# A change to a kernel

A Trainium2 kernel in Tile for eight cores. Each change is traced through the code before it is run; then its result is given, and at the end why.

## The reference

~~~python
import numpy as np
import jax
import jax.numpy as jnp
def _softmax(x, axis=-1):
    return jax.nn.softmax(x, axis=axis)
def _gelu(x):
    return jax.nn.gelu(x, approximate=True)
def _silu(x):
    return jax.nn.silu(x)
def _sigmoid(x):
    return jax.nn.sigmoid(x)
def _layernorm(x, axis=-1, eps=1e-05):
    m = jnp.mean(x, axis=axis, keepdims=True)
    v = jnp.var(x, axis=axis, keepdims=True)
    return (x - m) / jnp.sqrt(v + eps)
def _scatter_add(tgt, idx, src, axis=0):
    return tgt.at[idx].add(src)
def _segment_sum(src, seg, n):
    return jax.ops.segment_sum(src, seg, n)
kernel_name = 'mk_seq_preln_d1_jaxref_r8_80a1b8'
def setup_float32(seed: int=0):
    np.random.seed(seed)
    _w = jnp.asarray
    def _L0_attn_setup():
        import jax, jax.numpy as jnp
        import numpy as np
        HEAD_NUM = 16
        key = jax.random.key(0)
        ks = jax.random.split(key, 9)
        B, S, D = (4, 256, 128)
        def xavier(k, shape):
            limit = jnp.sqrt(6.0 / (shape[0] + shape[1]))
            return jax.random.uniform(k, shape, jnp.float32, -limit, limit)
        return {'x': jax.random.normal(ks[0], (B, S, D), jnp.float32), 'Wq': xavier(ks[1], (D, D)), 'bq': jnp.zeros((D,), jnp.float32), 'Wk': xavier(ks[2], (D, D)), 'bk': jnp.zeros((D,), jnp.float32), 'Wv': xavier(ks[3], (D, D)), 'bv': jnp.zeros((D,), jnp.float32), 'Wo': xavier(ks[4], (D, D)), 'bo': jnp.zeros((D,), jnp.float32)}
    _L0_attn_in = _L0_attn_setup()
    def _L0_ffn_setup():
        import jax, jax.numpy as jnp
        import numpy as np
        B, S, D, F, E = (2, 256, 128, 512, 8)
        LN_EPS = 1e-05
        def _layer_norm(x, gamma, beta):
            mu = jnp.mean(x, axis=-1, keepdims=True)
            var = jnp.mean(jnp.square(x - mu), axis=-1, keepdims=True)
            return (x - mu) * jax.lax.rsqrt(var + LN_EPS) * gamma + beta
        key = jax.random.key(0)
        ks = jax.random.split(key, 8)
        def xavier(k, shape):
            fan_in, fan_out = (shape[-1], shape[-2])
            a = jnp.sqrt(6.0 / (fan_in + fan_out))
            return jax.random.uniform(k, shape, jnp.float32, -a, a)
        return {'tgt': jax.random.normal(ks[0], (B, S, D), jnp.float32), 'Wr': xavier(ks[1], (E, D)), 'br': jnp.zeros((E,), jnp.float32), 'W1': xavier(ks[2], (E, F, D)), 'b1': jnp.zeros((E, F), jnp.float32), 'W2': xavier(ks[3], (E, D, F)), 'b2': jnp.zeros((E, D), jnp.float32), 'gamma': jnp.ones((D,), jnp.float32), 'beta': jnp.zeros((D,), jnp.float32)}
    _L0_ffn_in = _L0_ffn_setup()
    _d = {'L0_attn_x': _L0_attn_in['x'], 'L0_attn_Wq': _L0_attn_in['Wq'], 'L0_attn_bq': _L0_attn_in['bq'], 'L0_attn_Wk': _L0_attn_in['Wk'], 'L0_attn_bk': _L0_attn_in['bk'], 'L0_attn_Wv': _L0_attn_in['Wv'], 'L0_attn_bv': _L0_attn_in['bv'], 'L0_attn_Wo': _L0_attn_in['Wo'], 'L0_attn_bo': _L0_attn_in['bo'], 'L0_ffn_Wr': _L0_ffn_in['Wr'], 'L0_ffn_br': _L0_ffn_in['br'], 'L0_ffn_W1': _L0_ffn_in['W1'], 'L0_ffn_b1': _L0_ffn_in['b1'], 'L0_ffn_W2': _L0_ffn_in['W2'], 'L0_ffn_b2': _L0_ffn_in['b2'], 'L0_ffn_gamma': _L0_ffn_in['gamma'], 'L0_ffn_beta': _L0_ffn_in['beta']}
    _x0 = _d['L0_attn_x']
    _d['L0_attn_x'] = jax.random.normal(jax.random.fold_in(jax.random.key(0), 1), (8, 512, 128), dtype=_x0.dtype)
    del _x0
    return _d
def reference_float32(L0_attn_x, L0_attn_Wq, L0_attn_bq, L0_attn_Wk, L0_attn_bk, L0_attn_Wv, L0_attn_bv, L0_attn_Wo, L0_attn_bo, L0_ffn_Wr, L0_ffn_br, L0_ffn_W1, L0_ffn_b1, L0_ffn_W2, L0_ffn_b2, L0_ffn_gamma, L0_ffn_beta):
    def _L0_attn_ref(x, Wq, bq, Wk, bk, Wv, bv, Wo, bo):
        import jax, jax.numpy as jnp
        import numpy as np
        HEAD_NUM = 16
        B, S, D = x.shape
        H = HEAD_NUM
        hd = D // H
        def proj(W, b):
            return (x @ W.T + b).reshape(B, S, H, hd).transpose(0, 2, 1, 3)
        Q, K, V = (proj(Wq, bq), proj(Wk, bk), proj(Wv, bv))
        scale = 1.0 / jnp.sqrt(jnp.float32(hd))
        scores = jnp.einsum('bhqd,bhkd->bhqk', Q, K) * scale
        attn = jax.nn.softmax(scores, axis=-1)
        out = jnp.einsum('bhqk,bhkd->bhqd', attn, V)
        out = out.transpose(0, 2, 1, 3).reshape(B, S, D)
        return out @ Wo.T + bo
    def _L0_ffn_ref(tgt, Wr, br, W1, b1, W2, b2, gamma, beta):
        import jax, jax.numpy as jnp
        import numpy as np
        B, S, D, F, E = (2, 256, 128, 512, 8)
        LN_EPS = 1e-05
        def _layer_norm(x, gamma, beta):
            mu = jnp.mean(x, axis=-1, keepdims=True)
            var = jnp.mean(jnp.square(x - mu), axis=-1, keepdims=True)
            return (x - mu) * jax.lax.rsqrt(var + LN_EPS) * gamma + beta
        logits = jnp.einsum('bsd,ed->bse', tgt, Wr) + br
        top_v, top_i = jax.lax.top_k(logits, 2)
        top_w = jax.nn.softmax(top_v, axis=-1)
        n_exp = logits.shape[-1]
        router_w = jnp.sum(jax.nn.one_hot(top_i, n_exp, dtype=top_w.dtype) * top_w[..., None], axis=-2)
        h = jnp.einsum('bsd,efd->bsef', tgt, W1) + b1
        h = jax.nn.relu(h)
        o = jnp.einsum('bsef,edf->bsed', h, W2) + b2
        tgt2 = jnp.einsum('bsed,bse->bsd', o, router_w)
        return _layer_norm(tgt + tgt2, gamma, beta)
    x = L0_attn_x
    x = x + _L0_attn_ref(_layernorm(x, axis=-1), L0_attn_Wq, L0_attn_bq, L0_attn_Wk, L0_attn_bk, L0_attn_Wv, L0_attn_bv, L0_attn_Wo, L0_attn_bo)
    x = x + _L0_ffn_ref(_layernorm(x, axis=-1), L0_ffn_Wr, L0_ffn_br, L0_ffn_W1, L0_ffn_b1, L0_ffn_W2, L0_ffn_b2, L0_ffn_gamma, L0_ffn_beta)
    return x
_drawn_inputs = setup_float32
def setup_float32(seed=0):
    import zlib
    import numpy as np
    out = dict(_drawn_inputs(seed))
    spreads = {'L0_attn_bq': (0.0, 0.478),
     'L0_attn_bk': (0.0, 0.8),
     'L0_attn_bv': (0.0, 0.1),
     'L0_attn_bo': (0.0, 0.1),
     'L0_ffn_br': (0.0, 0.1),
     'L0_ffn_b1': (0.0, 0.1),
     'L0_ffn_b2': (0.0, 0.1),
     'L0_ffn_gamma': (1.0, 0.2),
     'L0_ffn_beta': (0.0, 0.1)}
    factors = {}
    for name, (base, spread) in spreads.items():
        noise = np.random.default_rng([zlib.crc32(name.encode()), seed]).standard_normal(out[name].shape)
        drawn = base * np.exp(spread * noise) if base else spread * noise
        out[name] = jnp.asarray(drawn.astype(out[name].dtype))
    for name, factor in factors.items():
        out[name] = (out[name] * factor).astype(out[name].dtype)
    return out
def setup_inputs():
    return {k: jnp.asarray(v).astype(jnp.bfloat16) for k, v in setup_float32(0).items()}
def reference(**inputs):
    out = reference_float32(**{k: v.astype(jnp.float32) for k, v in inputs.items()})
    return jax.tree.map(lambda v: v.astype(jnp.bfloat16), out)
~~~

## The kernel

This version passes the check below.

~~~python
import contextlib
import ml_dtypes
import numpy as np
import concourse.bass as bass
import concourse.tile as tile
from concourse import mybir
F32 = mybir.dt.float32
BF = mybir.dt.bfloat16
I32 = mybir.dt.int32
U32 = mybir.dt.uint32
ALU = mybir.AluOpType
AF = mybir.ActivationFunctionType
AX = mybir.AxisListType
ET = mybir.EngineType
PSUM = bass.MemoryType.PSUM
SCALE = float(1.0 / np.sqrt(8.0))
EPS = 1e-5
SAFE = 60.0
def input_shard_spec():
    m = ("core_a", "core_b", "hbm")
    return {
        "L0_attn_x": (m, None, None),
        "L0_ffn_W1": (m, None, None),
        "L0_ffn_W2": (m, None, None),
        "L0_ffn_b1": (m, None),
    }
class Plan:
    CAPS = {"s": 3, "o": 3, "v": 2, "y": 1, "x": 8}
    QUEUES = ("PE", "ACT", "DVE", "POOL")
    def __init__(self, slots):
        self.slots, self.tasks = slots, []
    def add(self, eng, dur, fn, deps=(), prio=0, cat=None, nb=1, slot=None):
        engs = (eng,) if isinstance(eng, str) else eng
        durs = (dur,) if isinstance(dur, (int, float)) else dur
        t = dict(engs=engs, durs=durs, fn=fn, deps=list(deps), prio=prio, cat=cat, nb=nb, slot=slot, users=[], fin=None, eng=None, n=len(self.tasks))
        self.tasks.append(t)
        return t
    @staticmethod
    def lat(a, b):
        if a == b:
            return 0 if a == "PE" else 130
        return 200 if a == "PE" else 180 if b == "PE" else 140
    def released(self, holder):
        if holder is None:
            return 0
        if holder["fin"] is None or any(u["fin"] is None for u in holder["users"]):
            return None
        return max([holder["fin"]] + [u["fin"] + 180 for u in holder["users"]])
    def run(self):
        free = dict.fromkeys(self.QUEUES, 0)
        slots = {c: [] for c in self.slots}
        banks = [None] * 8
        todo = list(self.tasks)
        while todo:
            best = None
            for t in todo:
                if any(d["fin"] is None for d in t["deps"]):
                    continue
                at, pick = 0, []
                if t["slot"]:
                    h = slots[t["slot"]]
                    if len(h) >= self.slots[t["slot"]]:
                        at = self.released(h[-self.slots[t["slot"]]])
                        if at is None:
                            continue
                if t["cat"]:
                    known = sorted((r, i) for i, r in enumerate(map(self.released, banks)) if r is not None)
                    if len(known) < t["nb"]:
                        continue
                    pick = [i for _, i in known[:t["nb"]]]
                    at = max(at, known[t["nb"] - 1][0])
                    mine = [self.released(b) for b in banks if b and b["cat"] == t["cat"]]
                    cap = 6 if t["cat"] == "o" and not any(o["cat"] == "s" for o in todo) else self.CAPS[t["cat"]]
                    over = len(mine) + t["nb"] - cap
                    if over > 0:
                        rel = sorted(r for r in mine if r is not None)
                        if len(rel) < over:
                            continue
                        at = max(at, rel[over - 1])
                opt = None
                for e, d in zip(t["engs"], t["durs"]):
                    es = self.QUEUES if e == "ALL" else () if e == "NET" else (e,)
                    b = max([at] + [free[x] for x in es] + [w["fin"] + self.lat(w["eng"], e) for w in t["deps"]])
                    if opt is None or b + d < opt[1]:
                        opt = (b, b + d, e, es)
                key = (opt[0], t["prio"], t["n"])
                if best is None or key < best[0]:
                    best = (key, t, opt, pick)
            assert best is not None, [t["n"] for t in todo]
            _, t, (b, f, e, es), pick = best
            t["start"], t["fin"], t["eng"], t["banks"] = b, f, e, pick
            for x in es:
                free[x] = f
            for i in pick:
                banks[i] = t
            if t["slot"]:
                slots[t["slot"]].append(t)
            todo.remove(t)
        for t in sorted(self.tasks, key=lambda t: (t["start"], t["n"])):
            t["fn"](t)
def kernel(tc, ins, outs):
    nc = tc.nc
    out = outs[0]
    I = {k[3:]: v for k, v in ins.items()}
    x = I["attn_x"]
    V, G, A, T = nc.vector, nc.gpsimd, nc.scalar, nc.tensor
    tab = np.zeros((128, 280), np.float32)
    tab[:, 0:128] = np.eye(128)
    for p in range(128):
        tab[p, 128 + 8 * (p // 8):128 + 8 * (p // 8) + 8] = 1.0
        tab[p, 256 + p // 8] = 1.0
        tab[p, 272:280] = np.arange(8)
    tab_d = nc.inline_tensor(tab, name="tabd")
    idb_d = nc.inline_tensor(np.eye(128).astype(ml_dtypes.bfloat16), name="idbd")
    with contextlib.ExitStack() as st:
        cp = st.enter_context(tc.tile_pool(name="const", bufs=1))
        wk = st.enter_context(tc.tile_pool(name="work", bufs=4))
        wk3 = st.enter_context(tc.tile_pool(name="work3", bufs=4))
        wp = st.enter_context(tc.tile_pool(name="wprob", bufs=8))
        bank = st.enter_context(tc.tile_pool(name="bank", bufs=1, space=PSUM))
        B = [bank.tile([128, 512], F32, name=f"bank{i}") for i in range(8)]
        def view(i, shape=(128, 512), dt=F32):
            n = int(np.prod(shape[1:]))
            ap = B[i][:].bitcast(BF)[:, 0:n] if dt == BF else B[i][:, 0:n]
            return ap.rearrange("p (a b) -> p a b", b=shape[2]) if len(shape) == 3 else ap
        x_sb = cp.tile([128, 4, 128], BF, name="x_sb")
        nc.sync.dma_start(out=x_sb[:], in_=x[0].rearrange("(p c) d -> p c d", p=128))
        identb = cp.tile([128, 128], BF, name="identb")
        nc.scalar.dma_start(out=identb[:], in_=idb_d[:, :])
        wsm = cp.tile([128, 4, 128], BF, name="wsm")
        nc.sync.dma_start(out=wsm[:, 1, :], in_=I["attn_Wk"][:, :])
        nc.scalar.dma_start(out=wsm[:, 0, :], in_=I["attn_Wq"][:, :])
        A.preload_act_table_set("natural_log_exp_and_others")
        bqk = cp.tile([128, 2], BF, name="bqk")
        nc.gpsimd.dma_start(out=bqk[:, 1:2], in_=I["attn_bk"][:].rearrange("(p o) -> p o", o=1))
        nc.gpsimd.dma_start(out=bqk[:, 0:1], in_=I["attn_bq"][:].rearrange("(p o) -> p o", o=1))
        nc.sync.dma_start(out=wsm[:, 2, :], in_=I["attn_Wv"][:, :])
        cst = cp.tile([128, 280], F32, name="cst")
        nc.sync.dma_start(out=cst[:], in_=tab_d[:, :])
        W1s = cp.tile([128, 4, 128], BF, name="W1s")
        nc.sync.dma_start(out=W1s[:], in_=I["ffn_W1"][0].rearrange("(fi p) d -> p fi d", p=128))
        W2s = cp.tile([128, 512], BF, name="W2s")
        nc.sync.dma_start(out=W2s[:], in_=I["ffn_W2"][0])
        def bcast(name, ap, n):
            t = cp.tile([128, n], BF, name=name)
            nc.sync.dma_start(out=t[:], in_=ap.partition_broadcast(128))
            return t
        bvB = bcast("bvB", I["attn_bv"][:], 128)
        b1r = cp.tile([4, 128], BF, name="b1r")
        nc.sync.dma_start(out=b1r[:], in_=I["ffn_b1"][0].rearrange("(fi p) -> fi p", p=128))
        nc.sync.dma_start(out=wsm[:, 3, :], in_=I["attn_Wo"][:, :])
        wr = cp.tile([8, 128], BF, name="wr")
        nc.sync.dma_start(out=wr[:], in_=I["ffn_Wr"][:, :])
        br = cp.tile([8, 1], BF, name="br")
        nc.sync.dma_start(out=br[:], in_=I["ffn_br"][:].rearrange("(p o) -> p o", o=1))
        boB = bcast("boB", I["attn_bo"][:], 128)
        b2p = cp.tile([128, 128], BF, name="b2p")
        G.memset(b2p[:], 0.0)
        nc.sync.dma_start(out=b2p[0:8, :], in_=I["ffn_b2"][:, :])
        gammaB = bcast("gammaB", I["ffn_gamma"][:], 128)
        betaB = bcast("betaB", I["ffn_beta"][:], 128)
        identf = cst[:, 0:128]
        hmask = cst[:, 256:272]
        iota8 = cst[:, 272:280]
        warm = cp.tile([128, 512], BF, name="warm")
        V.memset(warm[:], 0.0)
        epst = cp.tile([128, 1], F32, name="epst")
        G.memset(epst[:], EPS)
        onesb = cp.tile([128, 128], BF, name="onesb")
        G.memset(onesb[:], 1.0)
        Va = cp.tile([128, 4, 16, 9], BF, name="Va")
        G.memset(Va[:], 1.0)
        mhalf = cp.tile([128, 1], F32, name="mhalf")
        G.memset(mhalf[:], -0.5)
        econst = cp.tile([128, 1], F32, name="econst")
        G.memset(econst[:], float(np.e))
        xas, rbps = [], []
        for i in range(4):
            t = cp.tile([128, 128], F32, name=f"xa{i}")
            G.memset(t[:, 127:128], 1.0)
            xas.append(t)
            t = cp.tile([128, 128], BF, name=f"rbp{i}")
            G.memset(t[:], 0.0)
            rbps.append(t)
        aslow = cp.tile([128, 4, 16, 8], BF, name="aslow")
        G.memset(aslow[:], 0.0)
        Kzs = [cp.tile([128, 512], BF, name=f"Kz{h}") for h in range(16)]
        ybufs = [cp.tile([128, 128], BF, name=f"yb{c}") for c in range(4)]
        everys = [cp.tile([128, 8, 128], BF, name=f"every{c}") for c in range(4)]
        wown = [cp.tile([128, 512], BF, name=f"wown{i}") for i in range(2)]
        W1T = cp.tile([128, 8, 512], BF, name="W1T")
        W2T = cp.tile([128, 8, 512], BF, name="W2T")
        cc = st.enter_context(tc.collective(replica_groups=[list(range(8))], shared_outs=[W1T[:], W2T[:]] + [e[:] for e in everys], sems=6))
        def share(i, dst, src):
            cc.remote_dma_broadcast_einops(dst, src, remote_sem=cc.sems[i], repeat="R p f -> S p R f")
            cc.wait_inc(cc.sems[i], 16, acquire=[dst])
        st1 = cp.tile([128, 4, 6], F32, name="st1")
        mv1 = cp.tile([128, 4, 2], F32, name="mv1")
        rs1 = cp.tile([128, 4], F32, name="rs1")
        xn = cp.tile([128, 4, 128], BF, name="xn")
        bqkf = cp.tile([128, 2], F32, name="bqkf")
        G.tensor_copy(out=bqkf[:], in_=bqk[:])
        WT = cp.tile([128, 4, 128], BF, name="WT")
        xnT = cp.tile([128, 512], BF, name="xnT")
        KT = cp.tile([128, 512], BF, name="KT")
        QT = cp.tile([128, 512], BF, name="QT")
        with tc.manual_schedule(engines={ET.PE, ET.DVE, ET.Activation}):
            pd = view(7)
            for _ in range(7):
                T.matmul(pd, lhsT=warm[:, 0:128], rhs=warm[:], start=True, stop=True)
            for a in range(2):
                cs = slice(2 * a, 2 * a + 2)
                for c in (2 * a, 2 * a + 1):
                    V.bn_stats(out=st1[:, c, :], in_=x_sb[:, c, :])
                for c in (2 * a, 2 * a + 1):
                    V.bn_aggr(out=mv1[:, c, :], in_=st1[:, c, :])
                A.activation(rs1[:, cs], mv1[:, cs, 1], AF.Ln, bias=epst[:])
                A.activation(rs1[:, cs], rs1[:, cs], AF.Exp, scale=-0.5)
            pw = view(0, (128, 2, 128), BF)
            for i in range(2):
                T.transpose(pw[:, i, :], wsm[:, i, :], identb[:])
            A.copy(WT[:, 0:2, :], pw)
            pxs = []
            for a in range(2):
                px = view(1 + a, (128, 256), BF)
                pxs.append(px)
                for c in (2 * a, 2 * a + 1):
                    V.tensor_scalar(out=xn[:, c, :], in0=x_sb[:, c, :], scalar1=mv1[:, c, 0:1], scalar2=rs1[:, c:c + 1], op0=ALU.subtract, op1=ALU.mult)
                    T.transpose(px[:, 128 * (c % 2):128 * (c % 2) + 128], xn[:, c, :], identb[:])
            for a in range(2):
                V.tensor_copy(out=xnT[:, 256 * a:256 * a + 256], in_=pxs[a])
            pk, pq, pk2 = view(3), view(4), view(5)
            for o, i in ((pk2, 1), (pq, 0), (pk, 1)):
                for a in range(2):
                    s = slice(256 * a, 256 * a + 256)
                    T.matmul(o[:, s], lhsT=WT[:, i, :], rhs=xnT[:, s], start=True, stop=True)
            A.activation(QT[:], pq, AF.Identity, bias=bqkf[:, 0:1])
            V.tensor_scalar(out=Kzs[0][:], in0=pk2, scalar1=bqkf[:, 1:2], scalar2=hmask[:, 0:1], op0=ALU.add, op1=ALU.mult)
            A.activation(KT[:], pk, AF.Identity, bias=bqkf[:, 1:2])
        W1p = cp.tile([128, 4, 128], BF, name="W1p")
        WrT = cp.tile([128, 8], F32, name="WrT")
        blkb = cp.tile([128, 128], BF, name="blkb")
        qsq = cp.tile([128, 2, 512], BF, name="qsq")
        unsafe_i = cp.tile([128, 1], I32, name="unsafe_i")
        xb = cp.tile([128, 4, 128], F32, name="xb")
        nmx = cp.tile([128, 2], F32, name="nmx")
        wrp = cp.tile([8, 128], F32, name="wrp")
        wrf = cp.tile([8, 128], F32, name="wrf")
        sfl = cp.tile([128, 1], BF, name="sfl")
        def slow(t):
            fl = nc.values_load(unsafe_i[0:1, 0:1], min_val=0, max_val=1, skip_runtime_bounds_check_because="0/1 flag")
            with tc.If(fl != 0):
                with tc.For_i(0, 16, 1) as h:
                    Ks = wk.tile([128, 512], BF, name="sKz")
                    V.tensor_scalar(out=Ks[:], in0=KT[:], scalar1=hmask[:, bass.ds(h, 1)], scalar2=None, op0=ALU.mult)
                    for c in range(4):
                        s = view(t["banks"][0])
                        T.matmul(s[:], lhsT=QT[:, c * 128:(c + 1) * 128], rhs=Ks[:], start=True, stop=True)
                        m = wk.tile([128, 1], F32, name="sm")
                        V.reduce_max(out=m[:], in_=s[:], axis=AX.X)
                        nm = wk.tile([128, 1], F32, name="snm")
                        V.tensor_scalar(out=nm[:], in0=m[:], scalar1=-SCALE, scalar2=None, op0=ALU.mult)
                        Ps = wk.tile([128, 512], BF, name="sP")
                        A.activation(Ps[:], s[:], AF.Exp, scale=SCALE, bias=nm[:])
                        pt = view(t["banks"][1], (128, 4, 128), BF)
                        for kt in range(4):
                            T.transpose(pt[:, kt, :], Ps[:, kt * 128:(kt + 1) * 128], identb[:])
                        PT = wk.tile([128, 4, 128], BF, name="sPT")
                        V.tensor_copy(out=PT[:], in_=pt[:])
                        o = view(t["banks"][2], (128, 9))
                        for kt in range(4):
                            T.matmul(o[:], lhsT=PT[:, kt, :], rhs=Va[:, kt, bass.ds(h, 1), :].rearrange("p o k -> p (o k)"), start=(kt == 0), stop=(kt == 3))
                        r = wk.tile([128, 1], F32, name="sr")
                        V.reciprocal(r[:], o[:, 8:9])
                        V.tensor_scalar(out=aslow[:, c, bass.ds(h, 1), :].rearrange("p o k -> p (o k)"), in0=o[:, 0:8], scalar1=r[:], scalar2=None, op0=ALU.mult)
        plan = Plan({"P": 8, "hs": 4})
        add = plan.add
        downs = []
        EITHER, RELU, WCP = ("DVE", "ACT"), (600, 480), (335, 480)
        H = {}
        def ps(key, t, shape=(128, 512), dt=F32):
            H[key] = view(t["banks"][0], shape, dt)
            return H[key]
        masks = []
        for h in range(16):
            masks.append(add("DVE", 0, lambda _: None) if h < 1 else add("DVE", 265, lambda _, h=h: V.tensor_scalar(out=Kzs[h][:], in0=KT[:], scalar1=hmask[:, h:h + 1], scalar2=None, op0=ALU.mult), prio=-1 + h * 0.4))
        def f_pvv(t):
            pvv = ps("pvv", t, (128, 4, 128))
            for c in range(4):
                T.matmul(pvv[:, c, :], lhsT=xnT[:, c * 128:(c + 1) * 128], rhs=WT[:, 2, :], start=True, stop=True)
        def f_va(_):
            V.tensor_tensor(out=Va[:, :, :, 0:8], in0=H["pvv"][:].rearrange("p c (h e) -> p c h e", e=8),
                            in1=bvB[:].rearrange("p (h e) -> p h e", e=8).unsqueeze(1).to_broadcast([128, 4, 16, 8]), op=ALU.add)
        def f_pw2(t):
            p = ps("pw2", t, (128, 2, 128), BF)
            for i in range(2):
                T.transpose(p[:, i, :], wsm[:, 2 + i, :], identb[:])
        t_pw2 = add("PE", 132, f_pw2, prio=1, cat="o")
        t_wt2 = add("DVE", 202, lambda _: V.tensor_copy(out=WT[:, 2:4, :], in_=H["pw2"][:]), [t_pw2], prio=0.1)
        t_pw2["users"] = [t_wt2]
        t_pvv = add("PE", 264, f_pvv, [t_wt2], prio=1, cat="o")
        t_va = add("DVE", 602, f_va, [t_pvv], prio=0.5)
        t_pvv["users"] = [t_va]
        def f_w1p(_):
            G.tensor_tensor(out=W1p[:, :, 0:127], in0=W1s[:, :, 0:127], in1=W1s[:, :, 127:128].to_broadcast([128, 4, 127]), op=ALU.subtract)
        def f_pb1(t):
            pb1 = ps("pb1", t, (128, 4), BF)
            T.transpose(pb1[:], b1r[:], identb[0:4, 0:4])
        def f_tr(i):
            def f(t):
                p = ps("pt%d" % i, t, (128, 4, 128), BF)
                for j in range(4):
                    T.transpose(p[:, j, :], W1p[:, j, :] if i == 0 else W2s[:, 128 * j:128 * j + 128], identb[:])
            return f
        def cpy(t, out, in_):
            if t["eng"] == "DVE":
                V.tensor_copy(out=out, in_=in_)
            else:
                A.copy(out, in_)
        t_w1p = add("POOL", 1105, f_w1p, prio=1)
        t_xb = add("POOL", 990, lambda _: G.tensor_tensor(out=xb[:], in0=x_sb[:], in1=boB[:].unsqueeze(1).to_broadcast([128, 4, 128]), op=ALU.add), prio=9)
        t_pb1 = add("PE", 13, f_pb1, prio=2, cat="o")
        t_pb1c = add("DVE", 70, lambda _: V.tensor_copy(out=W1p[:, :, 127], in_=H["pb1"][:]), [t_pb1], prio=2)
        t_pb1["users"] = [t_pb1c]
        for i in (1, 0):
            t = add("PE", 264, f_tr(i), [t_w1p, t_pb1c] if i == 0 else [], prio=2, cat="o")
            t2 = add(EITHER, WCP, lambda t, i=i: cpy(t, wown[i][:], H["pt%d" % i][:].rearrange("p i f -> p (i f)")), [t], prio=2)
            t["users"] = [t2]
            t_sh = add("POOL", 150, lambda _, i=i: share(i, (W1T if i == 0 else W2T)[:], wown[i][:]), [t2], prio=0)
            H["sh", i] = add("NET", 5500, lambda _: None, [t_sh])
        t_bk = add("POOL", 230, lambda _: G.tensor_copy(out=blkb[:], in_=cst[:, 128:256]), prio=3)
        rm = []
        for i in range(2):
            t_q = add("POOL", 1107, lambda _, i=i: G.tensor_tensor(out=qsq[:, i, :], in0=(QT, KT)[i][:], in1=(QT, KT)[i][:], op=ALU.mult), prio=3)
            t_pn = add("PE", 264, lambda t, i=i: T.matmul(ps(("pn", i), t)[:], lhsT=blkb[:], rhs=qsq[:, i, :], start=True, stop=True), [t_bk, t_q], prio=3, cat="o")
            t_rm = add("DVE", 600, lambda _, i=i: V.reduce_max(out=nmx[:, i:i + 1], in_=H["pn", i][:], axis=AX.X), [t_pn], prio=3)
            t_pn["users"] = [t_rm]
            rm.append(t_rm)
        t = add("DVE", 70, lambda _: V.tensor_tensor(out=nmx[:, 0:1], in0=nmx[:, 0:1], in1=nmx[:, 1:2], op=ALU.mult), rm, prio=3)
        t = add("DVE", 70, lambda _: V.tensor_scalar(out=sfl[:], in0=nmx[:, 0:1], scalar1=(SAFE / SCALE) ** 2, scalar2=None, op0=ALU.is_le), [t], prio=3)
        t_pf = add("PE", 13, lambda t: T.matmul(ps("pf", t)[:, 0:1], lhsT=onesb[:], rhs=sfl[:], start=True, stop=True), [t], prio=3, cat="o")
        t_uns = add("DVE", 66, lambda _: V.tensor_scalar(out=unsafe_i[:], in0=H["pf"][:, 0:1], scalar1=127.5, scalar2=None, op0=ALU.is_lt), [t_pf], prio=3)
        t_pf["users"] = [t_uns]
        def f_wr(_):
            G.tensor_copy(out=wrf[:], in_=wr[:])
            G.tensor_scalar(out=wrp[:, 0:127], in0=wrf[:, 0:127], scalar1=wrf[:, 127:128], scalar2=None, op0=ALU.subtract)
            G.tensor_copy(out=wrp[:, 127:128], in_=br[:])
        t_wr = add("POOL", 1200, f_wr, prio=4)
        t_pwr = add("PE", 13, lambda t: T.transpose(ps("pwr", t, (128, 8))[:], wrp[:], identf[0:8, 0:8]), [t_wr], prio=4, cat="o")
        t_wrT = add("DVE", 73, lambda _: V.tensor_copy(out=WrT[:], in_=H["pwr"][:]), [t_pwr], prio=4)
        t_pwr["users"] = [t_wrT]
        def f_score(c, h):
            def f(t):
                s = ps(("sc", c, h), t, (128, 4, 128))
                for kt in range(4):
                    T.matmul(s[:, kt, :], lhsT=Kzs[h][:, kt * 128:(kt + 1) * 128], rhs=QT[:, c * 128:(c + 1) * 128], start=True, stop=True)
            return f
        def f_exp(c, h):
            def f(_):
                P = H["P", c, h] = wp.tile([128, 4, 128], BF, name="P")
                A.activation(P[:], H["sc", c, h][:], AF.Exp, scale=SCALE)
            return f
        def f_pv(c, h):
            def f(t):
                if h == 0:
                    ps(("pv", c), t, (128, 16, 9))
                for kt in range(4):
                    T.matmul(H["pv", c][:, h, :], lhsT=H["P", c, h][:, kt, :], rhs=Va[:, kt, h, :], start=(kt == 0), stop=(kt == 3))
            return f
        def chain(c, last):
            N = {}
            p0 = 1 + c * 0.01
            def tile_(n, shape, dt=F32, pool=wk):
                N[n] = pool.tile(list(shape), dt, name=n)
                return N[n]
            def dve(dur, fn, deps, prio=p0):
                return add("DVE", dur, lambda _: fn(), deps, prio)
            pvt = H["t_pv", c]
            t_rec = dve(165, lambda: V.reciprocal(tile_("rec", (128, 16))[:], H["pv", c][:, :, 8]), [pvt])
            t_at = dve(202, lambda: V.tensor_tensor(out=tile_("at", (128, 16, 8), BF)[:], in0=H["pv", c][:, :, 0:8], in1=N["rec"][:].unsqueeze(2).to_broadcast([128, 16, 8]), op=ALU.mult), [t_rec])
            H["t_pv0", c]["users"] = [t_rec, t_at]
            t_cp = dve(202, lambda: V.copy_predicated(N["at"][:].rearrange("p h e -> p (h e)"), unsafe_i[:].to_broadcast([128, 128]), aslow[:, c].rearrange("p h e -> p (h e)")), [t_at, H["slow"]])
            def pe(dur, fn, deps, cat="o", prio=-4):
                return add("PE", dur, fn, deps, prio, cat=cat)
            t_pt = pe(66, lambda t: T.transpose(ps(("pt", c), t, (128, 128), BF)[:], N["at"][:].rearrange("p h e -> p (h e)"), identb[:]), [t_cp])
            t_aT = dve(131, lambda: V.tensor_copy(out=tile_("aT", (128, 128), BF)[:], in_=H["pt", c][:]), [t_pt])
            t_pt["users"] = [t_aT]
            t_po = pe(66, lambda t: T.matmul(ps(("po", c), t, (128, 128))[:], lhsT=N["aT"][:], rhs=WT[:, 3, :], start=True, stop=True), [t_aT])
            t_x1 = dve(202, lambda: V.tensor_tensor(out=tile_("x1", (128, 128))[:], in0=H["po", c][:], in1=xb[:, c, :], op=ALU.add), [t_po, t_xb])
            t_po["users"] = [t_x1]
            def ln(xname, pre, dep):
                t = dve(202, lambda: V.bn_stats(out=tile_(pre + "s6", (128, 6))[:], in_=N[xname][:]), [dep])
                t_mv = dve(75, lambda: V.bn_aggr(out=tile_(pre + "mv", (128, 2))[:], in_=N[pre + "s6"][:]), [t])
                if last:
                    t = add("ACT", 188, lambda _: A.activation(tile_(pre + "rt", (128, 1))[:], N[pre + "mv"][:, 1:2], AF.Ln, bias=epst[:]), [t_mv], -1)
                    t = add("ACT", 94, lambda _: A.activation(tile_(pre + "rs", (128, 1))[:], N[pre + "rt"][:], AF.Exp, scale=-0.5), [t], -1)
                else:
                    t = dve(69, lambda: V.tensor_scalar(out=tile_(pre + "rt", (128, 1))[:], in0=N[pre + "mv"][:, 1:2], scalar1=EPS, scalar2=None, op0=ALU.add), [t_mv])
                    t = add("POOL", 505, lambda _: G.tensor_tensor(out=tile_(pre + "rs", (128, 1))[:], in0=N[pre + "rt"][:], in1=mhalf[:], op=ALU.pow), [t], 0)
                return t_mv, t
            _, t_rs = ln("x1", "a", t_x1)
            xa = xas[c]
            t_xa = dve(256, lambda: V.tensor_scalar(out=xa[:, 0:127], in0=N["x1"][:, 0:127], scalar1=N["amv"][:, 0:1], scalar2=N["ars"][:], op0=ALU.subtract, op1=ALU.mult), [t_rs])
            t_xn2 = add("POOL", 763, lambda _: G.tensor_scalar(out=tile_("xn2", (128, 128))[:], in0=N["x1"][:], scalar1=N["amv"][:, 0:1], scalar2=N["ars"][:], op0=ALU.subtract, op1=ALU.mult), [t_rs], 3)
            t_x1b = add("POOL", 381, lambda _: G.tensor_tensor(out=tile_("x1b", (128, 128))[:], in0=N["x1"][:], in1=betaB[:], op=ALU.add), [t_x1], 4)
            t_pxa = pe(130, lambda t: T.transpose(ps(("pxa", c), t, (128, 128))[:], xa[:], identf), [t_xa])
            t_xaT = dve(198, lambda: V.tensor_copy(out=tile_("xaT", (128, 128))[:], in_=H["pxa", c][:]), [t_pxa])
            t_xaTb = add("ACT" if last else "POOL", 200 if last else 230, lambda t: (A.copy if last else G.tensor_copy)(tile_("xaTb", (128, 128), BF)[:], N["xaT"][:]), [t_xaT], 0)
            t_pxa["users"] = [t_xaT]
            t_pl = pe(30, lambda t: T.matmul(ps(("pl", c), t, (128, 8))[:], lhsT=N["xaT"][:], rhs=WrT[:], start=True, stop=True), [t_xaT, t_wrT])
            t_lg = dve(73, lambda: V.tensor_copy(out=tile_("lg", (128, 8))[:], in_=H["pl", c][:]), [t_pl])
            t_pl["users"] = [t_lg]
            t_mx = dve(77, lambda: V.max(out=tile_("mx", (128, 8))[:], in_=N["lg"][:]), [t_lg])
            t_nd = dve(69, lambda: V.tensor_tensor(out=tile_("nd", (128, 1))[:], in0=N["mx"][:, 1:2], in1=N["mx"][:, 0:1], op=ALU.subtract), [t_mx])
            if last:
                t_ex = add("ACT", 94, lambda _: A.activation(tile_("ex", (128, 1))[:], N["nd"][:], AF.Exp), [t_nd], -1)
            else:
                t_ex = add("POOL", 505, lambda _: G.tensor_tensor(out=tile_("ex", (128, 1))[:], in0=econst[:], in1=N["nd"][:], op=ALU.pow), [t_nd], 0)
            t_ix = dve(77, lambda: V.max_index(out=tile_("ix", (128, 8), U32)[:], in_max=N["mx"][:], in_values=N["lg"][:]), [t_mx])
            t_ixf = dve(70, lambda: V.tensor_copy(out=tile_("ixf", (128, 2))[:], in_=N["ix"][:, 0:2]), [t_ix])
            t_o1 = dve(130, lambda: V.tensor_scalar(out=tile_("o1", (128, 8))[:], in0=iota8, scalar1=N["ixf"][:, 1:2], scalar2=None, op0=ALU.is_equal), [t_ixf])
            t_od = dve(130, lambda: V.scalar_tensor_tensor(out=tile_("od", (128, 8))[:], in0=iota8, scalar=N["ixf"][:, 0:1], in1=N["o1"][:], op0=ALU.is_equal, op1=ALU.subtract), [t_o1])
            t_e1 = dve(69, lambda: V.tensor_scalar(out=tile_("e1", (128, 1))[:], in0=N["ex"][:], scalar1=1.0, scalar2=None, op0=ALU.add), [t_ex])
            t_w0 = dve(75, lambda: V.reciprocal(tile_("w0", (128, 1))[:], N["e1"][:]), [t_e1])
            rbp = rbps[c]
            t_rb = dve(130, lambda: V.scalar_tensor_tensor(out=rbp[:, 0:8], in0=N["od"][:], scalar=N["w0"][:], in1=N["o1"][:], op0=ALU.mult, op1=ALU.add), [t_od, t_w0])
            def f_pr(t, g):
                if g == 0:
                    N["xr"] = [wk.tile([128, 4, 128], BF, name=f"xr{i}") for i in range(2)]
                pr = ps(("pr", c, g), t, (128, 4, 128))
                for i in range(4):
                    e = 4 * g + i
                    T.matmul(pr[:, i, :], lhsT=rbp[:, e:e + 1].to_broadcast([128, 128]), rhs=identb[:], start=True, stop=True)
            t_xr = []
            for g in range(2):
                t_pr = pe(270, lambda t, g=g: f_pr(t, g), [t_rb])
                t = dve(602, lambda g=g: V.tensor_tensor(out=N["xr"][g][:], in0=H["pr", c, g][:], in1=N["xaTb"][:].unsqueeze(1).to_broadcast([128, 4, 128]), op=ALU.mult), [t_pr, t_xaTb])
                t_pr["users"] = [t]
                t_xr.append(t)
            q0 = 4 + c * 0.1
            t_prt = pe(66, lambda t: T.transpose(ps(("prt", c), t, (128, 128), BF)[:], rbp[:], identb[:]), [t_rb], prio=q0)
            t_rT = dve(131, lambda: V.tensor_copy(out=tile_("rT", (128, 128), BF)[:], in_=H["prt", c][:]), [t_prt], prio=q0)
            t_prt["users"] = [t_rT]
            def f_b2(t):
                ps(("Y", c), t, (128, 128))
                T.matmul(H["Y", c][:], lhsT=N["rT"][:], rhs=b2p[:], start=True, stop=False, skip_group_check=True)
            t_b2 = pe(66, f_b2, [t_rT], "y", q0)
            prev = t_b2
            for e in range(8):
                def f_up(t, e=e):
                    hp = ps(("hp", c, e), t, (128, 4, 128))
                    for i in range(4):
                        T.matmul(hp[:, i, :], lhsT=W1T[:, e, 128 * i:128 * i + 128], rhs=N["xr"][e // 4][:, e % 4, :], start=True, stop=True)
                def f_relu(t, e=e):
                    hs = wk3.tile([128, 4, 128], BF, name="hs")
                    N["hs", e] = hs
                    if t["eng"] == "DVE":
                        V.tensor_scalar(out=hs[:], in0=H["hp", c, e][:], scalar1=0.0, scalar2=None, op0=ALU.max)
                    else:
                        A.activation(hs[:], H["hp", c, e][:], AF.Relu)
                def f_down(e=e):
                    for i in range(4):
                        T.matmul(H["Y", c][:], lhsT=N["hs", e][:, i, :], rhs=W2T[:, e, 128 * i:128 * i + 128], start=False, stop=(e == 7 and i == 3), skip_group_check=True)
                back = [downs[-4]] if len(downs) >= 4 else []
                t_up = pe(270, f_up, [t_xr[e // 4], H["sh", 0]] + back, "o", q0 + 0.01 * e + 0.005)
                t_re = add(EITHER, RELU, f_relu, [t_up], 2 + q0 + 0.01 * e, slot="hs")
                t_up["users"] = [t_re]
                t_dn = add("PE", 270, lambda _, f=f_down: f(), [t_re, prev, H["sh", 1]], q0 + 0.01 * e)
                t_re["users"] = [t_dn]
                downs.append(t_dn)
                prev = t_dn
            t_z = dve(202, lambda: V.tensor_tensor(out=tile_("z", (128, 128))[:], in0=H["Y", c][:], in1=N["xn2"][:], op=ALU.add), [prev, t_xn2])
            t_b2["users"] = [t_z]
            t_mv, t_rs = ln("z", "b", t_z)
            t_zc = dve(263, lambda: V.scalar_tensor_tensor(out=tile_("zc", (128, 128))[:], in0=N["z"][:], scalar=N["bmv"][:, 0:1], in1=gammaB[:], op0=ALU.subtract, op1=ALU.mult), [t_mv])
            t_y = dve(263, lambda: V.scalar_tensor_tensor(out=ybufs[c][:], in0=N["zc"][:], scalar=N["brs"][:], in1=N["x1b"][:], op0=ALU.mult, op1=ALU.add), [t_zc, t_rs, t_x1b])
            def f_out(_):
                share(2 + c, everys[c][:], ybufs[c][:])
                nc.sync.dma_start(out=out[:, :, :].rearrange("b (p c) d -> c p b d", p=128)[c], in_=everys[c][:])
            add("POOL", 150, f_out, [t_y], 0)
        H["slow"] = add("ALL", 1000, slow, [t_uns], prio=-9, cat="x", nb=3)
        for c in range(4):
            prev_pv = None
            for h in range(16):
                u = 16 * c + h
                t_s = add("PE", 270, f_score(c, h), [masks[h]], prio=-3 + u * 0.001, cat="s")
                t_e = add("ACT", 480, f_exp(c, h), [t_s] + [H["slow"]] * (u == 16), prio=-2, slot="P")
                t_s["users"] = [t_e]
                t_v = add("PE", 102, f_pv(c, h), [t_e, t_va] + ([prev_pv] if prev_pv else []), prio=0.5, cat="v" if h == 0 else None)
                t_e["users"] = [t_v]
                if h == 0:
                    H["t_pv0", c] = t_v
                prev_pv = t_v
                if u == 12:
                    H["t_pv6"] = t_v
            H["t_pv", c] = prev_pv
        H["slow"]["deps"].append(H["t_pv6"])
        for c in range(4):
            chain(c, c == 3)
        with tc.manual_schedule(engines={ET.PE, ET.DVE, ET.Activation, ET.Pool}):
            plan.run()
~~~

## The check

Each version is built for the chip and then run in the instruction-level simulator with its race detector on. The run must end, and the outputs must be finite and agree with the reference within bounds. A version can fail by a data race, a semaphore race, a deadlock, NaN or inf, wrong values, a read of memory that it has not written, or a refusal by the build. The simulator fills memory that was never written with NaN and refuses most reads of bytes that still belong to an earlier tile. Tile gives a tile its slot at its first write; tiles of one tag take their slots in the order in which the code first writes them, while other ready work may be reordered; a deadlock over slots is found when the kernel is built. The race detector takes semaphore waits and drains, with what follows from them, as order. Queue order serves between TensorE's matmuls and transposes, except in the row-tile case below; on another engine it does not order a compute instruction's write after an earlier compute instruction's read, whatever the distance. It also counts as data races, when nothing orders them, two engines on one PSUM bank and 32-partition quadrant, reads included; two matmuls from different row tiles of one tiling mode into one bank and quadrant; and two Pool instructions in which different Q7 cores both read or both write the same 16 partitions, the cores being counted from each operand's start partition. A wait on an engine's compute instruction covers its earlier compute instructions. Most reads of SBUF or PSUM bytes last written under another tensor's name are refused, padding included.

## Change 1, to the kernel above

~~~diff
--- before.py
+++ after.py
@@ -25,7 +25,7 @@
         "L0_ffn_b1": (m, None),
     }
 class Plan:
-    CAPS = {"s": 3, "o": 3, "v": 2, "y": 1, "x": 8}
+    CAPS = {"s": 5, "o": 3, "v": 2, "y": 1, "x": 8}
     QUEUES = ("PE", "ACT", "DVE", "POOL")
     def __init__(self, slots):
         self.slots, self.tasks = slots, []
@@ -40,16 +40,17 @@
         if a == b:
             return 0 if a == "PE" else 130
         return 200 if a == "PE" else 180 if b == "PE" else 140
-    def released(self, holder):
+    def released(self, holder, k=0):
         if holder is None:
             return 0
-        if holder["fin"] is None or any(u["fin"] is None for u in holder["users"]):
+        users = holder["users"][k:k + 1] if holder["cat"] == "s" else holder["users"]
+        if holder["fin"] is None or any(u["fin"] is None for u in users):
             return None
-        return max([holder["fin"]] + [u["fin"] + 180 for u in holder["users"]])
+        return max([holder["fin"]] + [u["fin"] + 180 for u in users])
     def run(self):
         free = dict.fromkeys(self.QUEUES, 0)
         slots = {c: [] for c in self.slots}
-        banks = [None] * 8
+        banks = [(None, 0)] * 8
         todo = list(self.tasks)
         while todo:
             best = None
@@ -64,12 +65,12 @@
                         if at is None:
                             continue
                 if t["cat"]:
-                    known = sorted((r, i) for i, r in enumerate(map(self.released, banks)) if r is not None)
+                    known = sorted((r, i) for i, r in enumerate(self.released(*b) for b in banks) if r is not None)
                     if len(known) < t["nb"]:
                         continue
                     pick = [i for _, i in known[:t["nb"]]]
                     at = max(at, known[t["nb"] - 1][0])
-                    mine = [self.released(b) for b in banks if b and b["cat"] == t["cat"]]
+                    mine = [self.released(*b) for b in banks if b[0] and b[0]["cat"] == t["cat"]]
                     cap = 6 if t["cat"] == "o" and not any(o["cat"] == "s" for o in todo) else self.CAPS[t["cat"]]
                     over = len(mine) + t["nb"] - cap
                     if over > 0:
@@ -91,8 +92,8 @@
             t["start"], t["fin"], t["eng"], t["banks"] = b, f, e, pick
             for x in es:
                 free[x] = f
-            for i in pick:
-                banks[i] = t
+            for k, i in enumerate(pick):
+                banks[i] = (t, k)
             if t["slot"]:
                 slots[t["slot"]].append(t)
             todo.remove(t)
@@ -104,12 +105,13 @@
     I = {k[3:]: v for k, v in ins.items()}
     x = I["attn_x"]
     V, G, A, T = nc.vector, nc.gpsimd, nc.scalar, nc.tensor
-    tab = np.zeros((128, 280), np.float32)
+    tab = np.zeros((128, 284), np.float32)
     tab[:, 0:128] = np.eye(128)
     for p in range(128):
         tab[p, 128 + 8 * (p // 8):128 + 8 * (p // 8) + 8] = 1.0
         tab[p, 256 + p // 8] = 1.0
         tab[p, 272:280] = np.arange(8)
+        tab[p, 280 + (p % 32) // 8] = 1.0
     tab_d = nc.inline_tensor(tab, name="tabd")
     idb_d = nc.inline_tensor(np.eye(128).astype(ml_dtypes.bfloat16), name="idbd")
     with contextlib.ExitStack() as st:
@@ -135,7 +137,7 @@
         nc.gpsimd.dma_start(out=bqk[:, 1:2], in_=I["attn_bk"][:].rearrange("(p o) -> p o", o=1))
         nc.gpsimd.dma_start(out=bqk[:, 0:1], in_=I["attn_bq"][:].rearrange("(p o) -> p o", o=1))
         nc.sync.dma_start(out=wsm[:, 2, :], in_=I["attn_Wv"][:, :])
-        cst = cp.tile([128, 280], F32, name="cst")
+        cst = cp.tile([128, 284], F32, name="cst")
         nc.sync.dma_start(out=cst[:], in_=tab_d[:, :])
         W1s = cp.tile([128, 4, 128], BF, name="W1s")
         nc.sync.dma_start(out=W1s[:], in_=I["ffn_W1"][0].rearrange("(fi p) d -> p fi d", p=128))
@@ -230,13 +232,10 @@
             for a in range(2):
                 V.tensor_copy(out=xnT[:, 256 * a:256 * a + 256], in_=pxs[a])
             pk, pq, pk2 = view(3), view(4), view(5)
-            for o, i in ((pk2, 1), (pq, 0), (pk, 1)):
-                for a in range(2):
-                    s = slice(256 * a, 256 * a + 256)
+            for a in range(2):
+                s = slice(256 * a, 256 * a + 256)
+                for o, i in ((pk2, 1), (pq, 0), (pk, 1)):
                     T.matmul(o[:, s], lhsT=WT[:, i, :], rhs=xnT[:, s], start=True, stop=True)
-            A.activation(QT[:], pq, AF.Identity, bias=bqkf[:, 0:1])
-            V.tensor_scalar(out=Kzs[0][:], in0=pk2, scalar1=bqkf[:, 1:2], scalar2=hmask[:, 0:1], op0=ALU.add, op1=ALU.mult)
-            A.activation(KT[:], pk, AF.Identity, bias=bqkf[:, 1:2])
         W1p = cp.tile([128, 4, 128], BF, name="W1p")
         WrT = cp.tile([128, 8], F32, name="WrT")
         blkb = cp.tile([128, 128], BF, name="blkb")
@@ -281,9 +280,13 @@
         def ps(key, t, shape=(128, 512), dt=F32):
             H[key] = view(t["banks"][0], shape, dt)
             return H[key]
-        masks = []
-        for h in range(16):
-            masks.append(add("DVE", 0, lambda _: None) if h < 1 else add("DVE", 265, lambda _, h=h: V.tensor_scalar(out=Kzs[h][:], in0=KT[:], scalar1=hmask[:, h:h + 1], scalar2=None, op0=ALU.mult), prio=-1 + h * 0.4))
+        t_qt = add("ACT", 571, lambda _: A.activation(QT[:], pq, AF.Identity, bias=bqkf[:, 0:1]), prio=-9)
+        t_kt = add("ACT", 571, lambda _: A.activation(KT[:], pk, AF.Identity, bias=bqkf[:, 1:2]), [t_qt], prio=-9)
+        masks = [add("DVE", 719, lambda _: V.tensor_scalar(out=Kzs[0][:], in0=pk2, scalar1=bqkf[:, 1:2], scalar2=hmask[:, 0:1], op0=ALU.add, op1=ALU.mult), prio=-9)]
+        for h in range(1, 16):
+            masks.append(add("DVE", 265, lambda _, h=h: V.tensor_scalar(out=Kzs[h][:], in0=KT[:], scalar1=hmask[:, h:h + 1], scalar2=None, op0=ALU.mult), [t_kt], prio=-1 + h * 0.4))
+        KTm = cp.tile([128, 4, 512], BF, name="KTm")
+        qms = [add("DVE", 265, lambda _, j=j: V.tensor_scalar(out=KTm[:, j, :], in0=KT[:], scalar1=cst[:, 280 + j:281 + j], scalar2=None, op0=ALU.mult), [masks[15]], prio=8) for j in range(4)]
         def f_pvv(t):
             pvv = ps("pvv", t, (128, 4, 128))
             for c in range(4):
@@ -291,14 +294,15 @@
         def f_va(_):
             V.tensor_tensor(out=Va[:, :, :, 0:8], in0=H["pvv"][:].rearrange("p c (h e) -> p c h e", e=8),
                             in1=bvB[:].rearrange("p (h e) -> p h e", e=8).unsqueeze(1).to_broadcast([128, 4, 16, 8]), op=ALU.add)
-        def f_pw2(t):
-            p = ps("pw2", t, (128, 2, 128), BF)
-            for i in range(2):
-                T.transpose(p[:, i, :], wsm[:, 2 + i, :], identb[:])
-        t_pw2 = add("PE", 132, f_pw2, prio=1, cat="o")
-        t_wt2 = add("DVE", 202, lambda _: V.tensor_copy(out=WT[:, 2:4, :], in_=H["pw2"][:]), [t_pw2], prio=0.1)
-        t_pw2["users"] = [t_wt2]
-        t_pvv = add("PE", 264, f_pvv, [t_wt2], prio=1, cat="o")
+        def f_pw2(i):
+            return lambda t: T.transpose(ps("pw%d" % i, t, (128, 128), BF), wsm[:, i, :], identb[:])
+        wo_here = add("NET", 800, lambda _: None)
+        t_wt = {}
+        for i in (2, 3):
+            t = add("PE", 66, f_pw2(i), [wo_here] if i == 3 else [], prio=1 if i == 2 else 3, cat="o")
+            t_wt[i] = add("DVE", 131, lambda _, i=i: V.tensor_copy(out=WT[:, i, :], in_=H["pw%d" % i]), [t], prio=0.1 if i == 2 else 3)
+            t["users"] = [t_wt[i]]
+        t_pvv = add("PE", 264, f_pvv, [t_wt[2]], prio=1, cat="o")
         t_va = add("DVE", 602, f_va, [t_pvv], prio=0.5)
         t_pvv["users"] = [t_va]
         def f_w1p(_):
@@ -360,9 +364,9 @@
                 P = H["P", c, h] = wp.tile([128, 4, 128], BF, name="P")
                 A.activation(P[:], H["sc", c, h][:], AF.Exp, scale=SCALE)
             return f
-        def f_pv(c, h):
+        def f_pv(c, h, first):
             def f(t):
-                if h == 0:
+                if first:
                     ps(("pv", c), t, (128, 16, 9))
                 for kt in range(4):
                     T.matmul(H["pv", c][:, h, :], lhsT=H["P", c, h][:, kt, :], rhs=Va[:, kt, h, :], start=(kt == 0), stop=(kt == 3))
@@ -385,7 +389,7 @@
             t_pt = pe(66, lambda t: T.transpose(ps(("pt", c), t, (128, 128), BF)[:], N["at"][:].rearrange("p h e -> p (h e)"), identb[:]), [t_cp])
             t_aT = dve(131, lambda: V.tensor_copy(out=tile_("aT", (128, 128), BF)[:], in_=H["pt", c][:]), [t_pt])
             t_pt["users"] = [t_aT]
-            t_po = pe(66, lambda t: T.matmul(ps(("po", c), t, (128, 128))[:], lhsT=N["aT"][:], rhs=WT[:, 3, :], start=True, stop=True), [t_aT])
+            t_po = pe(66, lambda t: T.matmul(ps(("po", c), t, (128, 128))[:], lhsT=N["aT"][:], rhs=WT[:, 3, :], start=True, stop=True), [t_aT, t_wt[3]])
             t_x1 = dve(202, lambda: V.tensor_tensor(out=tile_("x1", (128, 128))[:], in0=H["po", c][:], in1=xb[:, c, :], op=ALU.add), [t_po, t_xb])
             t_po["users"] = [t_x1]
             def ln(xname, pre, dep):
@@ -478,17 +482,31 @@
                 share(2 + c, everys[c][:], ybufs[c][:])
                 nc.sync.dma_start(out=out[:, :, :].rearrange("b (p c) d -> c p b d", p=128)[c], in_=everys[c][:])
             add("POOL", 150, f_out, [t_y], 0)
+        def f_group(c, j):
+            def f(t):
+                for r in range(4):
+                    H["sc", c, 4 * r + j] = view(t["banks"][r], (128, 4, 128))
+                for kt in range(4):
+                    for r in range(4):
+                        q = slice(32 * r, 32 * r + 32)
+                        T.matmul(H["sc", c, 4 * r + j][:, kt, :], lhsT=KTm[q, j, kt * 128:(kt + 1) * 128], rhs=QT[q, c * 128:(c + 1) * 128], start=True, stop=True)
+            return f
         H["slow"] = add("ALL", 1000, slow, [t_uns], prio=-9, cat="x", nb=3)
         for c in range(4):
             prev_pv = None
-            for h in range(16):
-                u = 16 * c + h
-                t_s = add("PE", 270, f_score(c, h), [masks[h]], prio=-3 + u * 0.001, cat="s")
-                t_e = add("ACT", 480, f_exp(c, h), [t_s] + [H["slow"]] * (u == 16), prio=-2, slot="P")
-                t_s["users"] = [t_e]
-                t_v = add("PE", 102, f_pv(c, h), [t_e, t_va] + ([prev_pv] if prev_pv else []), prio=0.5, cat="v" if h == 0 else None)
+            grouped = c >= 2
+            for n in range(16):
+                u = 16 * c + n
+                h = 4 * (n % 4) + n // 4 if grouped else n
+                if not grouped:
+                    t_s = add("PE", 270, f_score(c, h), [masks[h], t_qt] + ([t_s] if u else []), prio=-3 + u * 0.001, cat="s")
+                elif n % 4 == 0:
+                    t_s = add("PE", 500, f_group(c, n // 4), qms + [t_s], prio=-3 + u * 0.001, cat="s", nb=4)
+                t_e = add("ACT", 480, f_exp(c, h), [t_s] + [H["slow"]] * (u == 16), prio=-2 + u * 0.001, slot="P")
+                t_s["users"].append(t_e)
+                t_v = add("PE", 102, f_pv(c, h, n == 0), [t_e, t_va] + ([prev_pv] if prev_pv else []), prio=0.5, cat="v" if n == 0 else None)
                 t_e["users"] = [t_v]
-                if h == 0:
+                if n == 0:
                     H["t_pv0", c] = t_v
                 prev_pv = t_v
                 if u == 12:
~~~

### Trace

1. Hunks in order.
 - `CAPS["s"]` 3 to 5. `released` takes an index k, and for cat "s" looks only at user k. `banks` holds (task, k), starting as `(None, 0)`.
 - `tab` and `cst` grow to 284 columns, 280:284 being masks by (p % 32)//8.
 - The projection matmuls are reordered. The reads of `pq` (bank 4), `pk` (bank 3) and `pk2` (bank 5) leave the preamble.
 - Those reads become plan tasks `t_qt`, `t_kt` and `masks[0]`. New SBUF tile `KTm` [128,4,512] BF and four `qms` tasks.
 - `f_pw2` is split into one transpose and one copy each for Wv and Wo.
 - `f_pv` takes `first`, and `t_po` gains `t_wt[3]`.
 - `f_group` uses four K=32 row tiles into four banks for c = 2, 3. Scores are chained through `t_s`.

2. `released(k)`. Are users matched to banks? For c >= 2, h = 4*(n%4) + n//4, so r = n%4 and j = n//4. `f_group` puts head 4r+j in `banks[r]`, and `t_s["users"].append(t_e)` appends in order n%4 = 0..3. User r therefore reads bank r. For c < 2 there is one bank and k=0. These match.

3. `f_group` operands. Column 280+j selects partitions whose head within a quadrant is j, and partition p belongs to head p//8 = 4r+j. `KTm[q, j, ...]` and `QT[q, ...]` both start at partition 32r, which the Trainium skill's TensorE page asks of a row tile. The outputs of different r go to different banks, so two row tiles do not meet in one bank inside a group. Across groups, a bank taken over by another row tile was read by an exp on ScalarE in between; the new matmul waits for that read, and that read waited for the older matmul. Ordered.

4. `KTm` bytes: 4*512*2 = 4096 per partition. It is written by four tasks listed in `qms`, which are deps of every group. Every slice is written before the first group.

5. Moved reads of banks 3, 4 and 5. The planner starts with `banks = [(None, 0)] * 8`, and `released(None)` returns 0, so it counts all eight banks as free from time 0. `t_qt`, `t_kt` and `masks[0]` have no `cat`, so nothing marks banks 3, 4 and 5 as held. Program order is `sorted(self.tasks, key=... start, n)`, and Tile derives its dependencies from that order. Question: is any task writing bank 3 emitted before `t_kt` reads `pk`?

6. Planner by hand, start 0.
 - ACT: `t_qt` 0–571.
 - DVE: `masks[0]`, prio -9, 0–719.
 - POOL: `t_w1p` 0–1105, the lowest prio there.
 - NET: `wo_here` ends at 800.
 - PE: Wv transpose (prio 1) 0–66 picks (0, 0), which is bank 0. `t_pb1` 66–79 takes bank 1, since bank 0 has an unplanned user and returns None. `f_tr(1)` has no deps: 79–343, bank 2. The "o" count is then 3, within the cap.

7. Next on ACT. `t_kt` depends on `t_qt` with `lat(ACT, ACT)` = 130, so its earliest start is 701. The copy of `f_tr(1)` is `EITHER` with `WCP` = (335, 480).
 - On DVE it begins at max(719, 343+200) = 719 and ends at 1054.
 - On ACT it begins at max(571, 543) = 571 and ends at 1051.
 ACT ends earlier and is chosen, with start 571. The key is (start, prio, n), so 571 beats 701 whatever the prio of -9. ACT is busy until 1051, and `t_kt` gets start 1051.

8. Next on the other engines. At 719 DVE takes the Wv copy (719–850), then `t_pb1c` (850–920). Score (0,0) needs `masks[0]`: 719+180 = 899, and `t_qt`: 571+180 = 751. PE has been free since 343. The Wo transpose cannot start before 980, and `pvv` not before 1030. Score (0,0) therefore starts at 899.
 Its bank: bank 0 is released at 850+180 = 1030, bank 1 at 1100, bank 2 at 1231, and banks 3 to 7 at 0. The sorted first entry is (0, 3), so it picks bank 3.

9. Emission follows start: `f_score(0, 0)` at 899 comes before `t_kt` at 1051. It writes `view(3)` over all 512 columns on all 128 partitions with `start=True`. `t_kt` then runs `A.activation(KT[:], pk, ...)` with `pk = view(3)`. Tile sees a ScalarE read after the score matmul and makes it wait for that matmul. So there is no race, and the bytes are written: `KT` becomes head 0's raw scores plus bk, not the K projection. In the old code these three reads were emitted right after the projections, ahead of the plan.

10. Does any line save it? No dep ties a score to `t_kt`: the score's deps are `[masks[h], t_qt]`, and `masks[0]` reads `pk2`. `pq` and `pk2` are read by tasks of start 0, so those two are safe. Only `pk` is lost.

11. Consequence. `masks[1..15]`, `KTm`, `qsq[:, 1]` and the slow path all read `KT`, so heads 1 to 15 of every chunk use false keys. Raw scores have a spread of about 4 where K has about 1.3. The next scores times SCALE then spread by a few units, with tails far below fp32 overflow of exp; the result stays finite. Attention becomes sharper and attends to other rows, and routing shifts with it.

12. `t_q` for i=1 reads `KT` with no dep on `t_kt`. POOL order: `t_w1p` to 1105, `t_bk` to 1335, a share to 1485, q0 to 2592, then q1. That is after 1051, so `KT` has been written by then.

13. Planner stall with nb=4: "o" and "y" banks clear through the chains, which do not wait for later scores. "v" holds at most 2. Four banks become known, and no stall appears.

14. Weighing: the overwrite of bank 3 in steps 7 to 9 follows from fixed planner numbers, so it is certain on every run. The one narrow point is 1051 against 1054, and it is deterministic. No race or unwritten read comes before it. Forecast: finite but wrong values.

Verdict before the run: it gives wrong values (chance of passing: 5 in 100).

### Result

The version produced NaN or inf.

~~~text
concourse.bass_interp.WorkerFailure: Worker process crashed during simulation: 1 (exit code 1)
Worker 1 raised bass_rust.NonfiniteError: unnamed has 2 nonfinite elements, 0.1736111111111111%
~~~

## Trying a fix

Steps 8 to 10: the score takes bank 3 before `t_kt` reads `pk`. The message's 2 elements at 0.1736 percent make 1152, or 128 by 9: likely an `f_pv` output overflowing from false keys. `banks` must hold 3, 4, 5; `t_q` lacks its deps too.

~~~diff
--- before.py
+++ after.py
@@ -29,5 +29,5 @@
     QUEUES = ("PE", "ACT", "DVE", "POOL")
     def __init__(self, slots):
-        self.slots, self.tasks = slots, []
+        self.slots, self.tasks, self.held = slots, [], {}
     def add(self, eng, dur, fn, deps=(), prio=0, cat=None, nb=1, slot=None):
         engs = (eng,) if isinstance(eng, str) else eng
@@ -51,5 +51,5 @@
         free = dict.fromkeys(self.QUEUES, 0)
         slots = {c: [] for c in self.slots}
-        banks = [(None, 0)] * 8
+        banks = [(self.held.get(i), 0) for i in range(8)]
         todo = list(self.tasks)
         while todo:
@@ -284,4 +284,5 @@
         t_kt = add("ACT", 571, lambda _: A.activation(KT[:], pk, AF.Identity, bias=bqkf[:, 1:2]), [t_qt], prio=-9)
         masks = [add("DVE", 719, lambda _: V.tensor_scalar(out=Kzs[0][:], in0=pk2, scalar1=bqkf[:, 1:2], scalar2=hmask[:, 0:1], op0=ALU.add, op1=ALU.mult), prio=-9)]
+        plan.held = {i: dict(cat=None, fin=0, users=[u]) for i, u in ((3, t_kt), (4, t_qt), (5, masks[0]))}
         for h in range(1, 16):
             masks.append(add("DVE", 265, lambda _, h=h: V.tensor_scalar(out=Kzs[h][:], in0=KT[:], scalar1=hmask[:, h:h + 1], scalar2=None, op0=ALU.mult), [t_kt], prio=-1 + h * 0.4))
@@ -336,5 +337,5 @@
         rm = []
         for i in range(2):
-            t_q = add("POOL", 1107, lambda _, i=i: G.tensor_tensor(out=qsq[:, i, :], in0=(QT, KT)[i][:], in1=(QT, KT)[i][:], op=ALU.mult), prio=3)
+            t_q = add("POOL", 1107, lambda _, i=i: G.tensor_tensor(out=qsq[:, i, :], in0=(QT, KT)[i][:], in1=(QT, KT)[i][:], op=ALU.mult), [(t_qt, t_kt)[i]], prio=3)
             t_pn = add("PE", 264, lambda t, i=i: T.matmul(ps(("pn", i), t)[:], lhsT=blkb[:], rhs=qsq[:, i, :], start=True, stop=True), [t_bk, t_q], prio=3, cat="o")
             t_rm = add("DVE", 600, lambda _, i=i: V.reduce_max(out=nmx[:, i:i + 1], in_=H["pn", i][:], axis=AX.X), [t_pn], prio=3)
~~~

Bank 3 stays unknown to the planner until `t_kt` is placed, then frees 180 after its end, so the first score picks bank 6 and `KT` receives the projection. Banks 6 and 7 are free from 0, so the early starts should not move. The risks are a planner stall at `slow`, which needs three banks while five scores may wait on it, and a fault in the row tiles of `f_group`, which the NaN may have hidden. Both look smaller than the fault closed. Chance of passing: 85 in 100.

The patched version passed the check.

The run confirms the cure for the simulator; the patched version was not run on a chip. It gives up bank 3 until 1802, 180 after `t_kt` ends. "`banks` must hold 3, 4, 5" is too wide: only bank 3 was lost, and the reads of 4 and 5 have start 0. The new deps of `t_q` guard an order that the planner numbers already gave, and no run tested them alone.

## Why change 1 failed

A bank must count as held until its last reader is planned, unless its reads are sure to be issued before any task that writes it. The rule is the code's own: `released` returns None while a user has no `fin`. The preamble reads stood outside it, because the projections belong to no task. Before the change all three reads were issued ahead of the plan, so a planner that began with eight free banks was right.

On a chip the harm is the same: the program itself orders the overwrite before the read, and the slow path reads the same `KT`.

The trace in hindsight. Steps 6 to 9 hold on recount. Step 11 went wrong: "with tails far below fp32 overflow of exp; the result stays finite". It judged by a typical spread and never bounded the tail; step 14 and the verdict repeat the claim. Step 10's "No dep ties a score to `t_kt`" holds only for score (0,0), the one that mattered: `masks[1..15]` and `qms` depend on `t_kt`, directly or through `masks[15]`, so the scores that use them wait for it, and score (1,0), which uses `masks[0]`, waits through the chain of `t_s`. Step 11 also left out head 0 of chunks 2 and 3, whose scores `f_group` takes from `KTm` and so from the false `KT`.

The printed code gave reason to bound it. False keys are products already, and the 8 rows of one head share one query per column, so a query of large norm raises all of them together. A raw score spread of about 4 gives, with a query spread of about 1.1, √8·1.1·4 ≈ 12.4 before SCALE and about 4.4 after; with a key column and a query several times their usual norm, the exponent can approach 88. `f_exp` has only `scale=SCALE` and no bias. The `unsafe_i` path does not prevent an overflow: it replaces `at` afterwards, while the fast exp and PV matmul still run. So nonfinite deserved at least equal weight with wrong values.

To carry over. When preamble reads of fixed PSUM banks become planned tasks, check that the planner's initial bank state holds those banks until the reads, or that the reads are sure to be issued before any task that writes those banks. When corrupted data then feeds an exp without a maximum subtracted, bound the largest exponent, not the typical one, before calling the result finite.
